# A change to a kernel

A Trainium2 kernel in raw Bass. Each change is traced through the code before it is run; then its result is given, and at the end why.

## The inputs

From the reference program:

~~~python
kernel_name = 'mk_gnn_ffn_d2_gnn_r8_4d6b20'
~~~

The reference program's inputs, by name, type and shape:

~~~text
x: float32 [1250, 512]
src: int32 [21250]
dst: int32 [21250]
L0_gnn_W: float32 [512, 512]
L0_gnn_b: float32 [512]
L0_gnn_gamma: float32 [512]
L0_gnn_beta: float32 [512]
L0_ffn_Wq: float32 [512, 1024]
L0_ffn_bq: float32 [1024]
L0_ffn_keys: float32 [8, 2, 256, 64]
L0_ffn_w_down: float32 [65536, 512]
L0_ffn_w_up: float32 [65536, 512]
L1_gnn_W: float32 [512, 512]
L1_gnn_b: float32 [512]
L1_ffn_W: float32 [8, 512, 512]
~~~

## The kernel

This version passes the check below. Parts that the changes do not touch are left out, as marked.

~~~python
from contextlib import ExitStack
import numpy as np
import concourse.bass as bass
from concourse import mybir
F32 = mybir.dt.float32
F16 = mybir.dt.float16
I32 = mybir.dt.int32
I16 = mybir.dt.int16
U32 = mybir.dt.uint32
ALU = mybir.AluOpType
ACT = mybir.ActivationFunctionType
AX = mybir.AxisListType
P = 128
N = 1250
D = 512
E = 21250
NT = -(-N // P)
# ... lines 18 to 20 left out
H = 8
NK = 256
HK = H * 8
# ... lines 24 to 34 left out
CODES = NT * WIN
# ... lines 36 to 43 left out
HALVES = {9 + i: (i // 2, i % 2) for i in range(2 * EARLY)}
PART_AFTER = {w: p for w, (p, half) in HALVES.items() if half}
# ... lines 46 to 53 left out
GS = 2
SHARES = 2
NG = HK // GS
RING = 10
SPARE = P - LAST
HELD = -(-LAST // SPARE)
WIDTH = -(-HK // (HELD + 1))
OWN = HELD * WIDTH
GUESTS = HK - OWN
NG_LAST = OWN // GS
GROUPS = (NT - 1) * NG + NG_LAST
# ... lines 65 to 69 left out
LATE_AT = XR - PER_ROUND
MOST = (NPAD + BINS * (P - 1)) // P
FIRST_ROUND = 1
ROUNDS = FIRST_ROUND + -(-(MOST - EARLY_TILES) // PER_ROUND)
FEWEST = FIRST_ROUND + -(-(NT - EARLY_TILES) // PER_ROUND)
SLOTS = EARLY_TILES + (ROUNDS - FIRST_ROUND) * PER_ROUND
PLACES = BINS * NT + PER_ROUND
BATCHES = [(0, 4), (4, 7), (7, NT)]
SCALES_AFTER = {4: 0, 7: 1}
PLACED_AFTER = {5: 0}
CLEARS = -(-PLACES * ROW // NPAD)
WIDE = [(0, 512), (512, 512), (1024, NPAD - 1024)]
NU = NT
class Places:
# ... lines 84 to 90 stand in the diff
        self.finds = [s + s_lag + m_lag + 1 for s in scores]
        self.sums, self.best, self.place, self.codes = sums, sums + 1, sums + 2, sums + 3
        self.match, self.rows, self.index, self.exps, self.softmax = sums + 4, sums + 5, sums + 6, sums + 5, sums + 11
# ... lines 94 to 100 stand in the diff
GATHER, GATHERED, WEIGHT, WEIGHTED = 18, 20, 25, 27
SECOND = Places(-28, -23, -21, -18, 2, [-16, -12, -8, -4], 4, [2 * h - 8 for h in range(H)], 3, 2, 14)
def at_search(i, g):
    return [(i + a, FINAL if i + a == NT - 1 else (None, FIRST, SECOND, STEADY)[min(i + a, 3)], g - NG * (a - 1)) for a in (1, 2, 3) if i + a < NT and (a < 3 or i + a > 2)]
def groups_of(i):
    return NG if i < NT - 1 else NG_LAST
class AfterTile:
    def __init__(self, i):
        self.add, self.flip, self.stats, self.root, self.copy, self.inv = (9, 10, 10, 11, 12, 14) if i < NT - 1 else (8, 9, 9, 10, 11, 12)
        self.times = [14, 15, 16, 17] if i < NT - 1 else [12, 12, 13, 13]
        self.keep = 20 if i < NT - 1 else 14
UNIT_TILES = [(0, 1), (2, 3), (4, 5), (6, 7), (8, 9)]
PAIRED = 4
TWO_BANKS = (PAIRED - 1) * NU + 4
UNIT_MM, UNIT_ADD, WIDEN = {}, {}, {}
for p_ in range(PAIRED):
    step_, add_ = (5, 6) if p_ < PAIRED - 1 else (3, 4)
    for u_ in range(NU):
        m_ = (2 * p_ + 2) * NG + 22 + step_ * u_
# ... lines 120 to 122 left out
SCALED = {(2 * PAIRED) * NG + 28 + 3 * u_: u_ for u_ in range(NU)}
BEGUN = {(NT - 1) * NG + 23 + u_: u_ for u_ in range(3)}
for q_ in range(3):
    WIDEN[(NT - 1) * NG + (15, 19, 21)[q_]] = 3 * PAIRED + q_
# ... lines 127 to 138 left out
def lay_out(nc, ctx, k):
    def sb(name, cols, dt=F32, rows=P):
        return ctx.enter_context(nc.sbuf_tensor(name, [rows, cols], dt))
# ... lines 142 to 238 left out
    k.deg = sb("deg", 3 * NT)
    k.dsq = sb("dsq", 3 * NT)
# ... lines 241 to 256 left out
    k.best = sb("best", HK)
# ... lines 258 to 265 left out
    k.sm = sb("sm", HK)
    k.ex = k.sm
    k.ssum = sb("ssum", 2 * H)
    k.prob = sb("prob", 2 * HK)
    k.inner = sb("inner", HK)
# ... lines 271 to 298 left out
    def ps(name, cols, dt=F32):
        return ctx.enter_context(nc.psum_tensor(name, [P, cols], dt))
# ... lines 301 to 310 left out
    k.slot = [k.big[:, s * 1024:(s + 1) * 1024] for s in range(16)]
    k.slot += [k.AT[:, NT * NPAD // 2 + s * 1024:NT * NPAD // 2 + (s + 1) * 1024] for s in range(RING * GS - 16)]
    k.few = k.AT[:, 0:NT * NPAD // 2].bitcast(I16)
    k.few0 = k.wide[:, 0:NPAD // 2].bitcast(I16)
    k.Y = [banks[2], banks[5]]
    k.O = [k.tr[0][:, :], k.tr[1][:, :]]
    k.Yh = [banks[3], banks[4], banks[5], banks[1]]
# ... lines 318 to 324 left out
def program(nc, x_d, xt_d, src_d, dst_d, w0t_d, par_d, wq_d, keys_d, wdu_d, w1_d, b1_d, we_d, out_d):
    k = Net()
    with ExitStack() as ctx:
        k.nc = nc
        lay_out(nc, ctx, k)
        def sem(name):
            return ctx.enter_context(nc.semaphore(name))
# ... lines 332 to 379 left out
        k.dego_ready = sem("dego_ready")
        k.degosq_ready = sem("degosq_ready")
# ... lines 382 to 401 left out
        k.y_kept = sem("y_kept")
        k.sc_ready = sem("sc_ready")
# ... lines 404 to 406 left out
        k.y_hosted = sem("y_hosted")
# ... lines 408 to 429 left out
        k.exp_in = sem("exp_in")
        k.exp_done = sem("exp_done")
        k.prob_ready = sem("prob_ready")
        k.inner_ready = sem("inner_ready")
# ... lines 434 to 459 left out
        k.landed = [ctx.enter_context(nc.semaphore(f"landed{r}")) for r in range(RING)]
# ... lines 461 to 479 left out
def sync_program(sp, k):
    sp.wait_ge(k.edges_pre, 1)
    full, even = (NS - 1) * SPAN, EVEN * SPAN
    for c, d in enumerate((k.dst_d, k.src_d)):
        cols = slice(c * SPAN, (c + 1) * SPAN)
        sp.dma_start(k.ei[0:EVEN, cols], d[0:even].rearrange("(q n) -> q n", n=SPAN)).then_inc(k.edges_in, 16)
    for c, d in enumerate((k.dst_d, k.src_d)):
        cols = slice(c * SPAN, (c + 1) * SPAN)
# ... lines 488 to 515 left out
    sp.wait_ge(k.grp_done, GROUPS + RING)
# ... lines 517 to 531 left out
    landed = sp.snap(rounds * 16)
# ... lines 533 to 537 left out
    for r in range(XR):
        sp.wait_ge(k.stored[r], 16 if r < LATE_AT else landed)
        sp.sem_inc(k.finished, 1)
def pool_program(pool, k):
# ... lines 542 to 584 left out
    for t in range(NT):
# ... lines 586 to 589 left out
        pool.tensor_tensor(loops(t), loops(t), k.ident[:, :], ALU.subtract)
# ... lines 591 to 596 left out
    for i in range(NT):
        if i == 0:
            pool.wait_ge(k.cleared, 16 * CLEARS)
        for g in range(groups_of(i)):
            if g == 0:
                pool.wait_ge(k.idx_ready, i + SHARES if i else 1)
            if i == 0 and g and g % (NG // SHARES) == 0:
                pool.wait_ge(k.idx_ready, g // (NG // SHARES) + 1)
            n = i * NG + g
            r = n % RING
            pool.wait_ge(k.grp_done, n + 1)
            for s in range(GS):
                j = g * GS + s
                pool.indirect_dma_start(
                    out=k.slot[r * GS + s], out_offset=None, in_=k.wdu_d,
                    in_offset=bass.IndirectOffsetOnAxis(ap=k.idx[i % 2][:, j:j + 1], axis=0),
                ).then_inc(k.landed[r], 16)
# ... lines 614 to 642 left out
    pool.tensor_scalar(k.zxv[:, :, D + 2:ROW], k.ids.unsqueeze(2), -1.0, ID0, ALU.mult, ALU.add)
# ... lines 644 to 649 left out
    def store(m, r):
        pool.wait_ge(k.x4_done, m + 1)
        pool.sem_inc(k.x4_seen, 1)
# ... lines 653 to 673 left out
def column(eng, k, value, most):
    return k.nc.s_assert_within(eng.snap(value), 0, most,
                                skip_runtime_bounds_check_because="low <= row < NS, the looped row at most FIXED after it")
def XW_BANK(k, t):
    return k.banks[(3, 4, 5, 2)[t % 4]]
def act_program(act, k):
# ... lines 680 to 682 left out
    act.activation(k.iotaX, k.iotai[:, 0:P].unsqueeze(2).to_broadcast([P, P, BLOCK]), copy).then_inc(k.iota_ready, 1)
# ... lines 684 to 693 left out
    act.activation(k.wmean, k.banks[2], copy, scale=1.0 / D).then_inc(k.wmean_ready, 1)
# ... lines 695 to 701 left out
    def keep_xw(t):
# ... lines 703 to 705 left out
        else:
            act.activation(xw(t), XW_BANK(k, t), copy, scale=k.comb[:, t:t + 1]).then_inc(k.xw_ready, 1)
    def scale_early():
        act.wait_ge(k.coef_ready, 1)
        act.drain()
        for t in range(LATE):
            act.activation(xw(t), xw(t), copy, scale=k.comb[:, t:t + 1]).then_inc(k.xw_ready, 1)
    def roots():
        act.wait_ge(k.degs_ready, 1)
        act.activation(k.dsq[:, 0:2 * NT], k.deg[:, 0:2 * NT], ACT.Sqrt).then_inc(k.degsq_ready, 1)
        act.wait_ge(k.stats0, 1)
        act.activation(k.rs[:, 0:NT], k.mv[:, NT:2 * NT], ACT.Sqrt, bias=k.eps[:, :]).then_inc(k.sd0_ready, 1)
# ... lines 718 to 724 left out
    def row_sums(t):
# ... lines 726 to 730 left out
        act.activation(k.unused[t % 2 * 2], tile, copy, accum_out=k.rsum[:, t:t + 1]).then_inc(k.summed, 1)
        act.activation(k.unused[t % 2 * 2 + 1], tile, ACT.Square, bias=tile[:, 0:1], scale=-1.0,
                       accum_out=k.rsum[:, NT + t:NT + t + 1]).then_inc(k.summed, 1)
# ... lines 734 to 753 left out
    def row_roots(o):
        act.wait_ge(k.bnvar_ready, o + 2)
        act.activation(k.bsd[:, o:o + 2], k.bmv[:, FT + o:FT + o + 2], ACT.Sqrt, bias=k.eps[:, :]).then_inc(k.bnsd_ready, 1)
        table_of(ACT.Gelu, o + 1)
        act.wait_ge(k.bn_ready, o // 2 + 1)
    def gelu(o, i0, i1):
        piece = k.outT[:, o * NPAD + i0 * P:o * NPAD + i1 * P]
        act.activation(piece, piece, ACT.Gelu, bias=k.bsc[:, FT + o:FT + o + 1],
                       scale=k.bsc[:, o:o + 1]).then_inc(k.gelu_done, 1)
    table_of(ACT.Sqrt, 0)
# ... lines 764 to 766 left out
    table_of(ACT.Sqrt, 2)
# ... lines 768 to 771 left out
    table_of(ACT.Sqrt, 4)
    def y_root(i):
        act.wait_ge(k.yvar_ready, i + 1)
        act.activation(k.tsd[:, 0:1], k.tmv[:, 2:3], ACT.Sqrt, bias=k.eps[:, :]).then_inc(k.ysd_ready, 1)
    def x_root(i):
        act.wait_ge(k.xvar_ready, i + 1)
        act.activation(k.tsd[:, 1:2], k.tmv[:, 3:4], ACT.Sqrt, bias=k.eps[:, :]).then_inc(k.xsd_ready, 1)
    def copy_yT(i):
        act.wait_ge(k.yt_ready, i + 1)
        act.activation(k.yT[:, :], k.YT, copy).then_inc(k.yT_done, 1)
    def y_norm(i):
        act.wait_ge(k.yco_ready, i + 1)
        act.activation(k.y[:, :], k.x[:, i * D:(i + 1) * D], ACT.Identity, bias=k.yco[:, i % 2 * 2 + 1:i % 2 * 2 + 2],
                       scale=k.yco[:, i % 2 * 2:i % 2 * 2 + 1]).then_inc(k.y_ready, 1)
    def keep_y(i):
        if i >= 2:
            act.wait_ge(k.inner_ready, (i - 1) * NG)
# ... lines 789 to 792 left out
        act.activation(k.Y[i % 2], k.x[:, i * D:(i + 1) * D], ACT.Identity, bias=k.yco[:, i % 2 * 2 + 1:i % 2 * 2 + 2],
                       scale=k.yco[:, i % 2 * 2:i % 2 * 2 + 1]).then_inc(k.y_kept, 1)
    def tables():
# ... lines 796 to 799 left out
        act.activation(k.takes[:, LAST:P], k.ident[:, LAST:P], copy, scale=0.0)
        act.activation(k.hosts[:, :, 0:LAST], own.unsqueeze(1).to_broadcast([P, HELD, LAST]), copy, scale=0.0)
        act.activation(k.hosts[:, :, LAST:P], guests, copy)
        act.activation(k.both[:, :, 0:LAST], own.unsqueeze(1).to_broadcast([P, HELD, LAST]), copy)
# ... lines 804 to 807 left out
    def copy_q(i, c):
        act.wait_ge(k.q_ready, 4 * i + c + 1)
        if 2 * c + i * H >= 4:
            act.wait_ge(k.s_ready, i * H + 2 * c - 2)
        for h in (2 * c, 2 * c + 1):
            act.activation(k.qT[:, (h % 4) * P:(h % 4 + 1) * P], k.Q[:, (h % 4) * P:(h % 4 + 1) * P], ACT.Identity,
                           bias=k.par[:, 4 * FT + h:4 * FT + h + 1]).then_inc(k.qT_done, 1)
    def copy_scores(i, h):
# ... lines 816 to 818 left out
        act.activation(k.sc[h % 2].rearrange("p (c n) -> p c n", c=2), k.S[:, :, 0:NK], copy).then_inc(k.sc_ready, 1)
# ... lines 820 to 824 left out
            act.wait_ge(k.g_ready, units_through(q - 2) if q < LAST_WIDE - 1 else PAIRED * NU)
        for s, j in enumerate(UNIT_TILES[q // 3]):
            ins = act.activation(widened(k, q, s, n), k.few[:, j * NPAD + c0:j * NPAD + c0 + n], copy)
        ins.then_inc(k.wide_ready, 1)
    def scale_sums(t):
        act.wait_ge(k.g_used, (PAIRED - 1) * NU + t + 1)
        piece = k.agg1[:, t * D:(t + 1) * D]
        act.activation(piece, piece, copy, scale=k.dri[:, NT + t:NT + t + 1]).then_inc(k.sums_scaled, 1)
    def copy_xf(i):
        act.wait_ge(k.x2_flipped, i + 1)
        if i >= 3:
            act.wait_ge(k.g_ready, ((i - 3) // 2 + 1) * NU)
        act.activation(k.g[i % 3], k.TK[i % 2], copy).then_inc(k.xf_ready, 1)
    def keep_g(i):
# ... lines 839 to 846 stand in the diff
            y_root(i)
        if g == at.y_norm:
            y_norm(i)
        if g == at.y_copy:
            copy_yT(i)
        if g == at.y_keep and i < NT - 1:
            keep_y(i)
        if g in at.q_copy:
            copy_q(i, at.q_copy.index(g))
        if g in at.s_copy:
            copy_scores(i, at.s_copy.index(g))
        if g == at.exps:
            exps(i)
    def tile(i):
        for g in range(groups_of(i)):
            if i and g == AfterTile(i).root:
                x_root(i - 1)
            if i and g == AfterTile(i).copy:
                copy_xf(i - 1)
            if i and g == AfterTile(i).keep:
                keep_g(i - 1)
            for j, at, place in at_search(i, g):
                search_step(j, at, place)
            n = i * NG + g
            if n in WIDEN:
                widen(WIDEN[n])
            if n in SCALED:
                scale_sums(SCALED[n])
            if i == NT - 2 and g == TABLES:
                tables()
            if i == NT - 2 and g == ROUTED:
# ... lines 878 to 883 stand in the diff
                j = g * GS + s
                c = (n % DB) * GS + s
                to = k.ident[:, :] if i < NT - 1 else k.routes[:, j // WIDTH * P:(j // WIDTH + 1) * P]
                ins = act.activation(k.diag[:, c * P:(c + 1) * P], to, ACT.Relu,
                                     scale=k.inner[:, j:j + 1])
            ins.then_inc(k.diag_ready, 1)
    def first_scores(h):
        act.wait_ge(k.s_ready, h + 1)
        if h >= 4:
            act.wait_ge(k.topk_done, h - 3)
        act.activation(k.sc[h // 2 % 2].rearrange("p (c n) -> p c n", c=2), k.S[:, :, 0:NK], copy).then_inc(k.sc_ready, 1)
# ... lines 895 to 912 stand in the diff
    x_root(NT - 1)
    keep_g(NT - 1)
    def row_squares(t):
        less_mean = k.mv[:, t:t + 1]
        act.wait_ge(k.x3_done, t + 1)
        act.activation(less_mean, k.rsum[:, t:t + 1], copy, scale=-1.0 / D)
        act.drain()
        if t >= 2:
            act.wait_ge(k.var4_ready, t - 1)
        act.activation(k.squares[t % 2], k.zx[t][:, 0:D], ACT.Square, bias=less_mean,
                       accum_out=k.mv[:, NT + t:NT + t + 1]).then_inc(k.var4_ready, 1)
    for a, b in BATCHES:
        for t in range(a, b):
            row_squares(t)
        act.wait_ge(k.var4_ready, b)
        act.activation(k.rs[:, a:b], k.mv[:, NT + a:NT + b], ACT.Sqrt, bias=k.eps[:, :],
                       scale=1.0 / D).then_inc(k.sd4_ready, 1)
    def norm_z(m, part, r, landed):
        act.wait_ge(k.zn_ready, m)
        act.wait_ge(k.loaded[r], landed)
        act.activation(k.zn[part], k.xb[r][:, 0:D], ACT.Identity, bias=k.xb[r][:, D + 1:D + 2],
                       scale=k.xb[r][:, D:D + 1]).then_inc(k.zn_ready, 1)
# ... lines 935 to 947 left out
def dve_program(dve, k):
# ... lines 949 to 961 left out
    dve.tensor_reduce(k.mm[:, 0:1], ed, AX.X, ALU.min)
    dve.tensor_reduce(k.mm[:, 1:2], ed, AX.X, ALU.max)
    dve.drain()
    dve.tensor_tensor(ed, ed, md, ALU.subtract)
    dve.tensor_tensor(es, es, ms, ALU.subtract)
# ... lines 967 to 980 left out
    dve.tensor_reduce(k.mask, k.ident[:, :].rearrange("p (s c) -> p c s", c=4), AX.X, ALU.add)
    def one_hots(out, codes, n, block):
        cols = slice(block * BLOCK, (block + 1) * BLOCK)
        return dve.tensor_tensor(out[:, 0:n, cols], codes[:, cols].unsqueeze(1).to_broadcast([P, n, BLOCK]),
                                 k.iotaX[:, 0:n, :], ALU.is_equal)
    def histogram_hots():
        dve.wait_ge(k.edgeT_done, 4)
        for block in range(4):
            cols = slice(block * BLOCK, (block + 1) * BLOCK)
            dve.tensor_tensor(k.lo_hot[block].rearrange("p g s c -> p s g c"),
                              k.lo16[:, cols].rearrange("p (g c) -> p g c", c=4).unsqueeze(1).to_broadcast([P, WIN, BLOCK // 4, 4]),
                              k.iotaX[:, 0:WIN, :].rearrange("p s (g c) -> p s g c", c=4), ALU.is_equal)
            dve.tensor_tensor(k.hi_hot[block], k.hi16[:, cols].unsqueeze(1).to_broadcast([P, NW, BLOCK]),
                              k.iotaX[:, 0:NW, :], ALU.is_equal)
            dve.drain().then_inc(k.hist_ready, 1)
    def centered(f):
        dve.wait_ge(k.wmean_ready, 1)
        rows = k.w0[:, f * D:(f + 1) * D]
        dve.tensor_tensor(rows, rows, k.wmean, ALU.subtract).then_inc(k.wc_dve, 1)
    dve.wait_ge(k.lowT_ready, 1)
    lo, hi, ln, pos = (k.lh[:, c:c + 1] for c in range(4))
    dve.tensor_reduce(lo, k.acc[0][0:NW, 0:NS], AX.X, ALU.min)
    dve.tensor_reduce(hi, k.acc[0][0:NW, NS:2 * NS], AX.X, ALU.max)
# ... lines 1004 to 1008 left out
    dve.tensor_tensor(ln, hi, lo, ALU.subtract)
# ... lines 1010 to 1034 left out
    def row_moments():
# ... lines 1036 to 1039 left out
        dve.tensor_tensor(k.roff[:, 0:NT].unsqueeze(2), k.mv[:, 0:NT].unsqueeze(2), firsts, ALU.subtract)
# ... lines 1041 to 1043 left out
        dve.scalar_tensor_tensor(k.mv[:, NT:2 * NT], k.rsum[:, NT:2 * NT], 1.0 / D, k.roff[:, NT:2 * NT], ALU.mult, ALU.subtract)
        dve.drain().then_inc(k.stats0, 1)
    def marks(w, first, words, later):
# ... lines 1047 to 1050 left out
        for row in range(FIXED):
            for c in range(2):
                ins = dve.tensor_scalar(k.fixed[w % 3][2 * row + c], k.iota,
                                        k.key[:, 2 * row + c:KEYS][:, bass.ds(base, 1)], -float(CODES * w),
                                        ALU.subtract, ALU.is_equal)
# ... lines 1056 to 1058 left out
        with dve.Fori(first, end) as row:
            col = column(dve, k, (row + shift) * 2, 2 * (NS - 1))
            half = dve.snap((row & 1) * (2 * CODES))
            dve.wait_ge(k.looped_used, row + 1)
            for c in range(2):
                ins = dve.tensor_scalar(k.looped[:, c * CODES:][:, bass.ds(half, CODES)], k.iota,
                                        k.key[:, 2 * FIXED + c:KEYS][:, bass.ds(col, 1)],
                                        -float(CODES * w), ALU.subtract, ALU.is_equal)
# ... lines 1067 to 1080 left out
    def residual(t):
        tile = k.x[:, t * D:(t + 1) * D]
        dve.tensor_scalar(tile, tile, k.pq[:, t:t + 1], k.pq[:, NT + t:NT + t + 1], ALU.mult, ALU.subtract)
    def out_degrees(n, t0, t1):
        c0, cols, _ = DEGREES[n]
        dve.tensor_reduce(k.degout[:, n * NT + t0:n * NT + t1],
                          k.AT[:, t0 * NPAD:t1 * NPAD].rearrange("p (j c) -> p j c", c=NPAD)[:, :, c0:c0 + cols], AX.X, ALU.add)
# ... lines 1088 to 1093 left out
    dve.tensor_tensor(prod, k.tr[0][:, 0:4 * NW].rearrange("p (h c) -> p h c", c=4),
                      k.mask.unsqueeze(1).to_broadcast([P, NW, 4]), ALU.mult)
    dve.drain()
    dve.tensor_reduce(k.hs, prod, AX.X, ALU.add)
# ... lines 1098 to 1100 left out
    dve.tensor_scalar(k.deg[:, 0:NT], k.tr[1][:, 0:NT], 1.0, None, ALU.add)
    dve.tensor_scalar(k.deg[:, NT:2 * NT], k.tr[1][:, 0:NT], 1.0, None, ALU.max)
# ... lines 1103 to 1106 left out
    dve.reciprocal(k.dri[:, 0:2 * NT], k.dsq[:, 0:2 * NT])
    dve.wait_ge(k.sd0_ready, 1)
    dve.reciprocal(k.rs[:, NT:2 * NT], k.rs[:, 0:NT])
# ... lines 1110 to 1134 left out
    def row_scales(o):
        rows, shifts = slice(o, o + 2), slice(FT + o, FT + o + 2)
# ... lines 1137 to 1140 left out
        dve.tensor_tensor(k.bnm[:, rows], bias, k.bnm[:, rows], ALU.subtract)
        dve.wait_ge(k.bnsd_ready, o // 2 + 1)
        dve.reciprocal(k.bsd[:, rows], k.bsd[:, rows])
# ... lines 1144 to 1159 left out
    dve.tensor_scalar(k.deg[:, 2 * NT:3 * NT], k.degout[:, 0:NT], -1.0, 1.0, ALU.add, ALU.max)
    dve.drain().then_inc(k.dego_ready, 1)
# ... lines 1162 to 1172 left out
    def y_stats(i):
        dve.bn_stats(k.tst[:, 0:6], k.x[:, i * D:(i + 1) * D])
        dve.drain()
        dve.bn_aggr(k.tmv[:, 0:4:2], k.tst[:, 0:6]).then_inc(k.yvar_ready, 1)
    def y_inv(i):
        dve.wait_ge(k.ysd_ready, i + 1)
        inv = k.yco[:, i % 2 * 2:i % 2 * 2 + 1]
        dve.reciprocal(inv, k.tsd[:, 0:1])
        dve.drain()
        dve.scalar_tensor_tensor(k.yco[:, i % 2 * 2 + 1:i % 2 * 2 + 2], k.tmv[:, 0:1], -1.0, inv, ALU.mult,
                                 ALU.mult).then_inc(k.yco_ready, 1)
    def x_add(i):
        dve.wait_ge(k.grp_done, i * NG + groups_of(i) + RING)
# ... lines 1186 to 1192 left out
    def x_inv(i):
        dve.wait_ge(k.xsd_ready, i + 1)
        dve.reciprocal(k.tsd[:, 3:4], k.tsd[:, 1:2])
        dve.drain()
        dve.tensor_tensor(k.hco[:, 0:1], k.tsd[:, 3:4], k.dri[:, i + 2 * NT:i + 2 * NT + 1], ALU.mult).then_inc(k.hco_ready, 1)
    def center_w1():
        dve.wait_ge(k.share_psum, 1)
        for f in range(FT):
            dve.tensor_tensor(k.w1[f], k.w1[f], k.G[0], ALU.subtract).then_inc(k.w1_centred, 1)
# ... lines 1202 to 1209 left out
    def maxes(i, h):
        dve.wait_ge(k.sc_ready, i * H + h + 1)
# ... lines 1212 to 1219 left out
    def sums():
        dve.drain()
        shape = [P, H, 8, 8]
        t1 = k.top[:, 0:HK].rearrange("p (h a) -> p h a", h=H).unsqueeze(3).to_broadcast(shape)
        t2 = k.top[:, HK:2 * HK].rearrange("p (h b) -> p h b", h=H).unsqueeze(2).to_broadcast(shape)
        dve.tensor_tensor(k.all.rearrange("p (h a b) -> p h a b", h=H, a=8), t1, t2, ALU.add)
        dve.tensor_copy(k.topf[:, :], k.topi[:, :])
    def best():
        dve.drain()
        for h in range(H):
            dve.max(k.best[:, h * 8:h * 8 + 8], k.all[:, h * 64:(h + 1) * 64])
    def place():
        dve.drain()
        for h in range(H):
            dve.max_index(k.pos[:, h * 8:h * 8 + 8], k.best[:, h * 8:h * 8 + 8], k.all[:, h * 64:(h + 1) * 64])
    def codes():
        dve.drain()
        best = k.best[:, :].rearrange("p (h a) -> p h a", a=8)
        dve.tensor_tensor(k.sm[:, :].rearrange("p (h a) -> p h a", a=8), best,
                          best[:, :, 0:1].to_broadcast([P, H, 8]), ALU.subtract).then_inc(k.exp_in, 1)
# ... lines 1240 to 1243 left out
    def match():
        dve.drain()
        dve.tensor_tensor(k.pickh.rearrange("p (j a) -> p j a", a=8),
                          k.posf[:, :].unsqueeze(2).to_broadcast([P, 2 * HK, 8]),
                          k.iota8h[:, :].unsqueeze(1).to_broadcast([P, 2 * HK, 8]), ALU.is_equal)
    def rows():
        dve.drain()
        pick4 = k.pickh.rearrange("p (h j a) -> p h j a", h=2 * H, a=8)
        dve.tensor_tensor(pick4, pick4, k.topf[:, :].rearrange("p (h a) -> p h a", a=8).unsqueeze(2)
                          .to_broadcast([P, 2 * H, 8, 8]), ALU.mult)
    def index(i):
        dve.drain()
        dve.tensor_reduce(k.iab[:, :], k.pickh.rearrange("p (j a) -> p j a", a=8), AX.X, ALU.add)
        dve.drain()
        if i < NT - 1:
            dve.scalar_tensor_tensor(k.idx[i % 2][:, :], k.iab[:, 0:HK], float(NK), k.iab[:, HK:2 * HK],
                                     ALU.mult, ALU.add).then_inc(k.idx_ready, 1)
        else:
# ... lines 1262 to 1268 stand in the diff
        dve.reciprocal(k.ssum[:, H:2 * H], k.ssum[:, 0:H])
        dve.drain()
        dve.tensor_tensor(k.prob[:, (i % 2) * HK:(i % 2 + 1) * HK].rearrange("p (h a) -> p h a", a=8), ex,
                          k.ssum[:, H:2 * H].unsqueeze(2).to_broadcast([P, H, 8]), ALU.mult)
        dve.drain()
        if i == NT - 1:
            dve.sem_inc(k.weights_known, 1)
    def keep_rows():
        dve.wait_ge(k.rows_psum, 1)
        dve.tensor_copy(k.idx[(NT - 1) % 2][:, 0:OWN], k.gather_psum).then_inc(k.idx_ready, 1)
    def keep_weights():
        dve.wait_ge(k.weights_psum, 1)
        dve.tensor_copy(k.prob[:, (NT - 1) % 2 * HK:(NT - 1) % 2 * HK + OWN], k.weight_psum).then_inc(k.weights_kept, 1)
        dve.drain()
    def search_step(i, at, g):
        if g == at.y_stats:
            y_stats(i)
        if g == at.y_inv:
            y_inv(i)
        if g in at.maxes:
            maxes(i, at.maxes.index(g))
        if g in at.finds:
            finds(i, at.finds.index(g))
        if g == at.sums:
            sums()
        if g == at.best:
            best()
        if g == at.place:
            place()
        if g == at.codes:
            codes()
        if g == at.match:
            match()
        if g == at.rows:
            rows()
        if g == at.index:
# ... lines 1305 to 1312 stand in the diff
            if i and g == AfterTile(i).stats:
                x_stats(i - 1)
            if i and g == AfterTile(i).inv:
                x_inv(i - 1)
            if n in UNIT_ADD:
                add_unit(UNIT_ADD[n])
            if n - LATER_ADD in LATER:
                add_gelu(LATER[n - LATER_ADD])
            if n == W1_CENTRED:
# ... lines 1322 to 1346 stand in the diff
        for c in range(2):
            dve.max(k.top[:, c * HK + h * 8:c * HK + h * 8 + 8], both[:, c * NK:(c + 1) * NK])
        dve.drain()
        for c in range(2):
            ins = dve.max_index(k.topi[:, c * HK + h * 8:c * HK + h * 8 + 8],
                                k.top[:, c * HK + h * 8:c * HK + h * 8 + 8], both[:, c * NK:(c + 1) * NK])
        ins.then_inc(k.topk_done, 1)
        h = h + 1
        dve.wait_ge(k.s_ready, h + 1)
        for c in range(2):
            dve.max(k.top[:, c * HK + h * 8:c * HK + h * 8 + 8], k.S1[c])
        dve.drain()
        for c in range(2):
            ins = dve.max_index(k.topi[:, c * HK + h * 8:c * HK + h * 8 + 8],
                                k.top[:, c * HK + h * 8:c * HK + h * 8 + 8], k.S1[c])
        ins.then_inc(k.topk_done, 1)
    def first_part(b):
        hh = H // SHARES
        at, n = b * hh * 8, hh * 8
        heads = slice(at, at + n)
        dve.drain()
        shape = [P, hh, 8, 8]
        every = k.all[:, b * hh * 64:(b + 1) * hh * 64]
        t1 = k.top[:, at:at + n].rearrange("p (h a) -> p h a", h=hh).unsqueeze(3).to_broadcast(shape)
        t2 = k.top[:, HK + at:HK + at + n].rearrange("p (h b) -> p h b", h=hh).unsqueeze(2).to_broadcast(shape)
        dve.tensor_tensor(every.rearrange("p (h a b) -> p h a b", h=hh, a=8), t1, t2, ALU.add)
        rows_of = k.topf[:, 2 * at:2 * (at + n)]
        dve.tensor_copy(rows_of.rearrange("p (c j) -> p c j", c=2),
                        k.topi[:, :].rearrange("p (c j) -> p c j", c=2)[:, :, heads])
        dve.drain()
        for h in range(b * hh, (b + 1) * hh):
            dve.max(k.best[:, h * 8:h * 8 + 8], k.all[:, h * 64:(h + 1) * 64])
        dve.drain()
        for h in range(b * hh, (b + 1) * hh):
            dve.max_index(k.pos[:, h * 8:h * 8 + 8], k.best[:, h * 8:h * 8 + 8], k.all[:, h * 64:(h + 1) * 64])
        dve.drain()
        places = slice(2 * at, 2 * (at + n))
        dve.tensor_scalar(k.posab[:, 2 * at:2 * at + n], k.pos[:, heads], 3, None, ALU.logical_shift_right)
        dve.tensor_scalar(k.posab[:, 2 * at + n:2 * (at + n)], k.pos[:, heads], 7, None, ALU.bitwise_and)
        dve.drain()
        dve.tensor_copy(k.posf[:, places], k.posab[:, places])
        dve.drain()
        marked = k.pickh[:, 8 * 2 * at:8 * 2 * (at + n)]
        dve.tensor_tensor(marked.rearrange("p (j a) -> p j a", a=8),
                          k.posf[:, places].unsqueeze(2).to_broadcast([P, 2 * n, 8]),
                          k.iota8h[:, :].unsqueeze(1).to_broadcast([P, 2 * n, 8]), ALU.is_equal)
        dve.drain()
        marked4 = marked.rearrange("p (h j a) -> p h j a", h=2 * hh, a=8)
        dve.tensor_tensor(marked4, marked4, rows_of.rearrange("p (h a) -> p h a", a=8).unsqueeze(2)
                          .to_broadcast([P, 2 * hh, 8, 8]), ALU.mult)
        dve.drain()
        dve.tensor_reduce(k.iab[:, places], marked.rearrange("p (j a) -> p j a", a=8), AX.X, ALU.add)
        dve.drain()
        dve.scalar_tensor_tensor(k.idx[0][:, heads], k.iab[:, 2 * at:2 * at + n], float(NK),
                                 k.iab[:, 2 * at + n:2 * (at + n)], ALU.mult, ALU.add).then_inc(k.idx_ready, 1)
    y_stats(0)
# ... lines 1403 to 1422 stand in the diff
    dve.tensor_tensor(lt8, k.iota8[:, :].unsqueeze(1).to_broadcast([P, BINS, BINS]),
                      k.iota8[:, :].unsqueeze(2).to_broadcast([P, BINS, BINS]), ALU.is_lt)
    x_add(NT - 1)
    x_stats(NT - 1)
    x_inv(NT - 1)
    dve.drain()
    def row_scales(n):
        a, b = BATCHES[n]
        dve.wait_ge(k.sd4_ready, n + 1)
        inv = k.zxv[:, a:b, D:D + 1]
        less_mean = k.mv[:, a:b].unsqueeze(2)
        dve.reciprocal(inv, k.rs[:, a:b].unsqueeze(2))
        dve.tensor_tensor(k.z0[:, a:b].unsqueeze(2), k.zxv[:, a:b, 0:1], less_mean, ALU.add)
        dve.drain()
        dve.tensor_tensor(k.z0[:, a:b].unsqueeze(2), k.z0[:, a:b].unsqueeze(2), inv, ALU.mult)
        dve.tensor_tensor(k.zxv[:, a:b, D + 1:D + 2], less_mean, inv, ALU.mult)
        dve.drain()
    def binned(a, b, firsts):
        gtb = k.gtb.rearrange("p (t b) -> p t b", t=NT)[:, a:b, :]
        dve.tensor_tensor(gtb, k.bins[:, :].unsqueeze(1).to_broadcast([P, b - a, BINS - 1]),
                          firsts.to_broadcast([P, b - a, BINS - 1]), ALU.is_lt)
        dve.drain()
        dve.tensor_reduce(k.mem[:, a:b], gtb, AX.X, ALU.add)
        dve.drain()
        dve.tensor_tensor(k.sel.rearrange("p (t b) -> p t b", t=NT)[:, a:b, :],
                          k.iota8[:, :].unsqueeze(1).to_broadcast([P, b - a, BINS]),
                          k.mem[:, a:b].unsqueeze(2).to_broadcast([P, b - a, BINS]), ALU.is_equal).then_inc(k.sel_ready, 1)
    def placed(n):
# ... lines 1451 to 1455 left out
        dve.tensor_reduce(k.posn[:, a:b], rank.rearrange("p (t b) -> p t b", b=BINS), AX.X, ALU.add)
# ... lines 1457 to 1461 left out
    def scaled(n):
        a, b = BATCHES[n]
        row_scales(n)
        binned(a, b, k.z0[:, a:b].unsqueeze(2))
    for t in range(NT):
# ... lines 1467 to 1470 left out
        dve.scalar_tensor_tensor(k.zx[t][:, 0:D], k.F[t % 6], k.dri[:, NT + t:NT + t + 1],
                                 k.x[:, t * D:(t + 1) * D], ALU.mult, ALU.add,
                                 accum_out=k.rsum[:, t:t + 1]).then_inc(k.x3_done, 1)
# ... lines 1474 to 1483 left out
    dve.tensor_tensor(cmp_, k.RK[1][:, 0:BINS].unsqueeze(2).to_broadcast([P, BINS, NT]),
                      k.thr[:, :].unsqueeze(1).to_broadcast([P, BINS, NT]), ALU.is_gt)
    dve.drain()
    dve.tensor_reduce(k.tiles, cmp_, AX.X, ALU.add)
    dve.drain()
    dve.tensor_tensor(lt8, lt8, k.tiles.unsqueeze(1).to_broadcast([P, BINS, BINS]), ALU.mult)
    dve.drain()
    dve.tensor_reduce(k.base, lt8, AX.X, ALU.add)
    dve.drain()
    cmps = k.cmps.rearrange("p (m b) -> p m b", m=SLOTS)
    dve.tensor_tensor(cmps, k.base.unsqueeze(1).to_broadcast([P, SLOTS, BINS]),
                      k.iotas.unsqueeze(2).to_broadcast([P, SLOTS, BINS]), ALU.is_le)
    dve.drain()
    dve.tensor_reduce(k.binf, cmps, AX.X, ALU.add)
    dve.drain()
    dve.tensor_tensor(cmps, cmps, k.base.unsqueeze(1).to_broadcast([P, SLOTS, BINS]), ALU.mult)
# ... lines 1500 to 1502 left out
    dve.tensor_reduce(k.begins, cmps, AX.X, ALU.max)
    dve.drain()
    dve.scalar_tensor_tensor(k.ati, k.at, -float(NT), k.begins, ALU.add, ALU.subtract)
# ... lines 1506 to 1512 left out
    dve.tensor_reduce(k.fullf, k.begun, AX.X, ALU.add)
# ... lines 1514 to 1516 left out
    def finish(m, part, r, stored):
        if stored is not None:
# ... lines 1519 to 1533 left out
def pe_program(pe, k):
# ... lines 1535 to 1555 left out
        ins = pe.transpose(k.acc[0][0:NW, c * NS:(c + 1) * NS], k.ov[:, (2 + c) * NW:(3 + c) * NW],
                           k.ident[0:NS, 0:NS])
# ... lines 1558 to 1593 left out
    def window(w, first, words, later):
# ... lines 1595 to 1607 left out
        with pe.Fori(first, end) as row:
            col = column(pe, k, (row + shift) * 2, 2 * (NS - 1))
            half = pe.snap((row & 1) * (2 * CODES))
            pe.wait_ge(k.looped_ready, row + 1)
            for c in range(2):
                ins = chunk(w, col, 2 * FIXED + c, k.looped[:, c * CODES:][:, bass.ds(half, CODES)], False, False)
# ... lines 1614 to 1640 left out
    pe.sem_inc(k.looped_used, 2)
# ... lines 1642 to 1655 left out
    for w in range(6, NW):
# ... lines 1657 to 1663 left out
        if w in HALVES:
            p, half = HALVES[w]
            part(p, range(half * NT // 2, (half + 1) * NT // 2))
    for w in range(NW, 9 + 2 * EARLY):
        p, half = HALVES[w]
        part(p, range(half * NT // 2, (half + 1) * NT // 2))
# ... lines 1670 to 1688 left out
    def flip_y(i):
        pe.wait_ge(k.y_ready, i + 1)
        for f in range(FT):
            ins = pe.transpose(k.YT[:, f * P:(f + 1) * P], k.y[:, f * P:(f + 1) * P], ident)
        ins.then_inc(k.yt_ready, 1)
    def queries(i, c):
        pe.wait_ge(k.yT_done, i + 1)
        if c:
            pe.wait_ge(k.qT_done, i * H + 2 * c)
        for h in (2 * c, 2 * c + 1):
            for f in range(FT):
                ins = pe.matmul(k.Q[:, (h % 4) * P:(h % 4 + 1) * P],
                                k.wq[:, f * H * P + h * P:f * H * P + (h + 1) * P],
                                k.yT[:, f * P:(f + 1) * P], start=(f == 0), stop=(f == FT - 1))
        ins.then_inc(k.q_ready, 1)
    def scores(i, h):
        pe.wait_ge(k.qT_done, i * H + h + 1)
        if i * H + h:
            pe.wait_ge(k.sc_ready, i * H + h)
        for c in range(2):
            half = slice(64 * c, 64 * c + 64)
            ins = pe.matmul(k.S[:, c, 0:NK], k.qT[half, (h % 4) * P:(h % 4 + 1) * P],
                            k.keys[half, h * NK:(h + 1) * NK], start=True, stop=True)
# ... lines 1712 to 1728 left out
        ins = pe.matmul(k.TK[i % 2], k.g[i % 3][:, f * P:(f + 1) * P], k.w1[f], start=(f == 0), stop=(f == FT - 1))
# ... lines 1730 to 1736 left out
    def unit(n):
# ... lines 1738 to 1742 left out
        if n == TWO_BANKS:
            pe.wait_ge(k.inner_ready, (NT - 1) * NG)
# ... lines 1745 to 1759 left out
    def host_y(places):
        pe.wait_ge(k.inner_ready, (NT - 2) * NG)
        pe.wait_ge(k.sc_ready, NT * H)
        for h in places:
            ins = pe.matmul(k.Yh[h], k.both[:, h, :], k.y[:, :], start=True, stop=True)
        ins.then_inc(k.y_hosted, 1)
    def host_rows():
# ... lines 1767 to 1770 left out
        for h in range(HELD):
            ins = pe.matmul(k.gather_psum[:, h * WIDTH:(h + 1) * WIDTH], k.hosts[:, h, :], rows[:, HK - WIDTH:HK],
                            start=False, stop=(h == HELD - 1))
        ins.then_inc(k.rows_psum, 1)
    def host_weights():
        weights = k.prob[:, (NT - 1) % 2 * HK:((NT - 1) % 2 + 1) * HK]
        pe.wait_ge(k.weights_known, 1)
        pe.matmul(k.weight_psum, k.takes, weights[:, 0:OWN], start=True, stop=False)
        for h in range(HELD):
            ins = pe.matmul(k.weight_psum[:, (h + 1) * WIDTH - GUESTS:(h + 1) * WIDTH], k.hosts[:, h, :], weights[:, OWN:HK],
# ... lines 1781 to 1794 left out
    def search_step(i, at, g):
        if g == at.y_flip:
            flip_y(i)
        if g in at.queries:
            queries(i, at.queries.index(g))
        if g in at.scores:
            scores(i, at.scores.index(g))
    def tile(i):
        for g in range(groups_of(i)):
            for j, at, place in at_search(i, g):
                search_step(j, at, place)
            n = i * NG + g
# ... lines 1807 to 1830 left out
            for s in range(GS):
                row = k.slot[(n % RING) * GS + s][:, D:2 * D]
                c = ((n % DB) * GS + s) * P
                ins = pe.matmul(k.O[i % 2], k.diag[:, c:c + P], row,
                                start=(g == 0 and s == 0), stop=(g == groups_of(i) - 1 and s == GS - 1))
            ins.then_inc(k.grp_done, 1)
    pe.sem_inc(k.grp_done, RING)
    def first_scores(h):
        pe.wait_ge(k.qT_done, h + 1)
        if h == 1:
            pe.wait_ge(k.x1_done, 4)
        elif h % 2:
            pe.wait_ge(k.topk_done, h - 1)
        elif h:
            pe.wait_ge(k.sc_ready, h // 2)
        for c in range(2):
            half = slice(64 * c, 64 * c + 64)
            ins = pe.matmul(k.S1[c] if h % 2 else k.S[:, c, 0:NK], k.qT[half, (h % 4) * P:(h % 4 + 1) * P],
                            k.keys[half, h * NK:(h + 1) * NK], start=True, stop=True)
        ins.then_inc(k.s_ready, 1)
    unread(k.YT, k.wq[:, 0:D], 3)
    flip_y(0)
    for c in range(4):
# ... lines 1854 to 1861 stand in the diff
    for f in range(FT):
        times_w1(NT - 1, f)
    def earlier(n, tiles, begin):
        b = BATCHES[n][1]
        for t in tiles:
            c = max(BATCHES[n][0], t + 1)
            ins = pe.matmul(k.RK[0][:, c * BINS:b * BINS].rearrange("p (t b) -> p t b", b=BINS), k.ones1,
                            k.sel[:, t * BINS:(t + 1) * BINS].unsqueeze(1).to_broadcast([P, b - c, BINS]),
                            start=begin and t == 0, stop=(t == b - 2))
        return ins
    def ranks(n):
        a, b = BATCHES[n]
        if n:
# ... lines 1875 to 1908 left out
    def expert(m, part, freed, then):
# ... lines 1910 to 1912 left out
        if freed is not None:
# ... lines 1914 to 1916 left out
        if then is not None:
# ... lines 1918 to 1955 left out
~~~

## The check

Each version is built for the chip and then run in the instruction-level simulator with its race detector on. The run must end, and the outputs must be finite and agree with the reference within bounds. A version can fail by a data race, a semaphore race, a deadlock, NaN or inf, wrong values, a read of memory that it has not written, or a refusal by the build. The simulator fills memory that was never written with NaN and refuses most reads of bytes that still belong to an earlier tile.

## Change 1, to the kernel above

~~~diff
--- before.py
+++ after.py
@@ -84,7 +84,7 @@
     def __init__(self, y_stats, y_inv, y_norm, y_copy, y_keep, queries, q_lag, scores, s_lag, m_lag, sums):
         self.y_stats, self.y_root, self.y_inv, self.y_norm, self.y_flip = y_stats, y_stats, y_inv, y_norm, y_norm
         self.y_copy, self.y_keep = y_copy, y_keep
-        self.queries, self.q_copy = queries, [q + q_lag for q in queries]
+        self.queries, self.q_copy = queries, [None if q is None else q + q_lag for q in queries]
         self.scores = scores
         self.s_copy = [s + s_lag for s in scores]
         self.maxes = [s + s_lag + m_lag for s in scores]
@@ -94,7 +94,8 @@
 STEADY = Places(-36, -32, -32, -28, 2, [8 * c - 28 for c in range(4)], 4, [4 * h - 24 for h in range(H)], 4, 3, 13)
 LATER = {2 + 3 * i: 4 + i for i in range(NT - 4)}
 W1_MEANS, W1_CENTRED, LATER_ADD = NG + 3, NG + 6, 3
-FIRST = Places(-6, -4, -3, -1, 1, [0, 2, 6, 8], 1, [2 * h + 2 for h in range(H)], 1, 1, 19)
+FIRST = Places(None, None, None, None, 1, [None, None, 6, 8], 1, [2 * h + 2 for h in range(H)], 1, 1, 19)
+FIRST_GROUPS, HALF_GROUPS = (2, 4), NG // SHARES
 FINAL = Places(-36, -32, -32, -28, 2, [8 * c - 28 for c in range(4)], 4, [4 * h - 24 for h in range(H)], 4, 3, 13)
 FINAL.codes, FINAL.match, FINAL.rows, FINAL.index = 15, 16, 16, 17
 TABLES, ROUTES, ROUTED, HOSTS, LAST_HOST = 1, 4, 7, 12, 28
@@ -839,8 +840,12 @@
         act.wait_ge(k.g_psum, i + 1)
         act.wait_ge(k.hco_ready, i + 1)
         act.activation(k.g[i % 3], k.TK[i % 2], copy, scale=k.hco[:, 0:1]).then_inc(k.g_kept, 1)
+    def first_exps(b):
+        half = slice(b * HK // SHARES, (b + 1) * HK // SHARES)
+        act.wait_ge(k.exp_in, b + 1)
+        act.activation(k.ex[:, half], k.sm[:, half], ACT.Exp).then_inc(k.exp_done, 1)
     def exps(i):
-        act.wait_ge(k.exp_in, i + 1)
+        act.wait_ge(k.exp_in, i + SHARES)
         act.activation(k.ex[:, :], k.sm[:, :], ACT.Exp).then_inc(k.exp_done, 1)
     def search_step(i, at, g):
         if g == at.y_root:
@@ -878,6 +883,8 @@
                 keep_routes()
             if i == NT - 1 and g == 0:
                 act.wait_ge(k.routes_ready, 1)
+            if n == FIRST_GROUPS[1]:
+                first_exps(1)
             act.wait_ge(k.inner_ready, n + 1)
             act.wait_ge(k.grp_done, n + 1 - DB + RING)
             for s in range(GS):
@@ -895,18 +902,21 @@
     y_root(0)
     y_norm(0)
     copy_yT(0)
+    y_root(1)
+    act.wait_ge(k.dego_ready, 1)
+    act.activation(k.dsq[:, 2 * NT:3 * NT], k.deg[:, 2 * NT:3 * NT], ACT.Sqrt).then_inc(k.degosq_ready, 1)
+    y_norm(1)
     for c in range(4):
         copy_q(0, c)
         if c == 3:
+            copy_yT(1)
             gelu(2, 4, NT)
             gelu(3, 4, NT)
         first_scores(2 * c)
+    for c in range(2):
+        copy_q(1, c)
     keep_y(0)
-    exps(0)
-    act.wait_ge(k.dego_ready, 1)
-    act.activation(k.dsq[:, 2 * NT:3 * NT], k.deg[:, 2 * NT:3 * NT], ACT.Sqrt).then_inc(k.degosq_ready, 1)
-    for g in range(FIRST.y_root, 0):
-        search_step(1, FIRST, g)
+    first_exps(0)
     for i in range(NT):
         tile(i)
     copy_xf(NT - 1)
@@ -1262,7 +1272,7 @@
             dve.scalar_tensor_tensor(k.iab[:, 0:HK], k.iab[:, 0:HK], float(NK), k.iab[:, HK:2 * HK],
                                      ALU.mult, ALU.add).then_inc(k.rows_known, 1)
     def softmax(i):
-        dve.wait_ge(k.exp_done, i + 1)
+        dve.wait_ge(k.exp_done, i + SHARES)
         ex = k.ex[:, :].rearrange("p (h a) -> p h a", a=8)
         dve.tensor_reduce(k.ssum[:, 0:H], ex, AX.X, ALU.add)
         dve.drain()
@@ -1305,8 +1315,25 @@
             index(i)
         if g == at.softmax:
             softmax(i)
+    def products(i, g):
+        n = i * NG + g
+        r = n % RING
+        if g == 0:
+            if i < NT - 1:
+                dve.wait_ge(k.y_kept, i + 1)
+            else:
+                dve.wait_ge(k.y_hosted, 2)
+        dve.wait_ge(k.landed[r], (n // RING + 1) * (16 * GS))
+        for s in range(GS):
+            j = g * GS + s
+            row = k.slot[r * GS + s][:, 0:D]
+            ins = dve.tensor_tensor_reduce(
+                out=row, in0=row, in1=k.Y[i % 2] if i < NT - 1 else k.Yh[j // WIDTH],
+                scale=k.prob[:, (i % 2) * HK + j:(i % 2) * HK + j + 1], scalar=0.0, op0=ALU.mult, op1=ALU.add,
+                accum_out=k.inner[:, j:j + 1])
+        ins.then_inc(k.inner_ready, 1)
     def tile(i):
-        for g in range(groups_of(i)):
+        for g in range(0 if i else FIRST_GROUPS[1], groups_of(i)):
             n = i * NG + g
             if i and g == AfterTile(i).add:
                 x_add(i - 1)
@@ -1322,25 +1349,11 @@
                 center_w1()
             for j, at, place_ in at_search(i, g):
                 search_step(j, at, place_)
-            r = n % RING
             if i == NT - 2 and g == GATHERED:
                 keep_rows()
             if i == NT - 2 and g == WEIGHTED:
                 keep_weights()
-            if g == 0:
-                if i < NT - 1:
-                    dve.wait_ge(k.y_kept, i + 1)
-                else:
-                    dve.wait_ge(k.y_hosted, 2)
-            dve.wait_ge(k.landed[r], (n // RING + 1) * (16 * GS))
-            for s in range(GS):
-                j = g * GS + s
-                row = k.slot[r * GS + s][:, 0:D]
-                ins = dve.tensor_tensor_reduce(
-                    out=row, in0=row, in1=k.Y[i % 2] if i < NT - 1 else k.Yh[j // WIDTH],
-                    scale=k.prob[:, (i % 2) * HK + j:(i % 2) * HK + j + 1], scalar=0.0, op0=ALU.mult, op1=ALU.add,
-                    accum_out=k.inner[:, j:j + 1])
-            ins.then_inc(k.inner_ready, 1)
+            products(i, g)
     def first_pair(h):
         dve.wait_ge(k.sc_ready, h // 2 + 1)
         both = k.sc[h // 2 % 2]
@@ -1403,20 +1416,43 @@
     y_inv(0)
     for i in range(1, 4):
         add_gelu(i)
-    for b in range(SHARES):
-        first_pair(4 * b)
-        first_pair(4 * b + 2)
-        first_part(b)
-    sums_of = k.best[:, :].rearrange("p (h a) -> p h a", a=8)
-    dve.tensor_tensor(k.sm[:, :].rearrange("p (h a) -> p h a", a=8), sums_of,
-                      sums_of[:, :, 0:1].to_broadcast([P, H, 8]), ALU.subtract).then_inc(k.exp_in, 1)
-    dve.sem_inc(k.sc_ready, H // 2)
-    softmax(0)
+    dve.drain()
+    y_stats(1)
+    y_inv(1)
     dve.wait_ge(k.degosq_ready, 1)
     dve.reciprocal(k.dri[:, 2 * NT:3 * NT], k.dsq[:, 2 * NT:3 * NT])
-    dve.drain()
-    for g in range(FIRST.y_stats, 0):
-        search_step(1, FIRST, g)
+    def first_softmax(b):
+        hh = H // SHARES
+        half = slice(b * hh * 8, (b + 1) * hh * 8)
+        ex = k.ex[:, half].rearrange("p (h a) -> p h a", a=8)
+        dve.wait_ge(k.exp_done, b + 1)
+        dve.tensor_reduce(k.ssum[:, b * hh:(b + 1) * hh], ex, AX.X, ALU.add)
+        dve.drain()
+        dve.reciprocal(k.ssum[:, H + b * hh:H + (b + 1) * hh], k.ssum[:, b * hh:(b + 1) * hh])
+        dve.drain()
+        dve.tensor_tensor(k.prob[:, half].rearrange("p (h a) -> p h a", a=8), ex,
+                          k.ssum[:, H + b * hh:H + (b + 1) * hh].unsqueeze(2).to_broadcast([P, hh, 8]), ALU.mult)
+        dve.drain()
+    def less_best(b):
+        half = slice(b * HK // SHARES, (b + 1) * HK // SHARES)
+        sums_of = k.best[:, half].rearrange("p (h a) -> p h a", a=8)
+        dve.tensor_tensor(k.sm[:, half].rearrange("p (h a) -> p h a", a=8), sums_of,
+                          sums_of[:, :, 0:1].to_broadcast([P, H // SHARES, 8]), ALU.subtract).then_inc(k.exp_in, 1)
+    first_pair(0)
+    first_pair(2)
+    first_part(0)
+    less_best(0)
+    first_pair(4)
+    first_softmax(0)
+    for g in range(FIRST_GROUPS[0]):
+        products(0, g)
+    first_pair(6)
+    dve.sem_inc(k.sc_ready, H // 2)
+    for g in range(*FIRST_GROUPS):
+        products(0, g)
+    first_part(1)
+    less_best(1)
+    first_softmax(1)
     for i in range(NT):
         tile(i)
     lt8 = k.lt8.rearrange("p (a b) -> p a b", a=BINS)
@@ -1854,8 +1890,9 @@
         queries(0, c)
         first_scores(2 * c)
         first_scores(2 * c + 1)
-    for g in range(FIRST.y_flip, 0):
-        search_step(1, FIRST, g)
+    flip_y(1)
+    for c in range(2):
+        queries(1, c)
     for i in range(NT):
         tile(i)
     flip_x2(NT - 1)
~~~

### Trace

1. The hunks in order.
 - `Places`: `q_copy` keeps None.
 - Constants: `FIRST` loses its y steps and its first two query steps. `FIRST_GROUPS = (2, 4)` and `HALF_GROUPS = 16` are new.
 - ACT: `first_exps(b)` works on halves of `sm`/`ex` with `exp_in` and `exp_done`, and `exps` now waits `i + SHARES`.
 - ACT `tile`: `first_exps(1)` is called at n == 4.
 - ACT prologue: `y_root(1)`, the out-degree Sqrt, `y_norm(1)`, `copy_yT(1)`, `copy_q(1, 0..1)`, `keep_y(0)`, `first_exps(0)`.
 - DVE `softmax`: `exp_done` threshold `i + SHARES`.
 - DVE `products` is split out of `tile`, and `tile(0)` starts at g = 4.
 - DVE prologue: `y_stats(1)`/`y_inv(1)` early, then halves of softmax interleaved with groups 0..3.
 - PE prologue: `flip_y(1)`, `queries(1, 0..1)`.

2. None in `Places`. `q_copy` becomes [None, None, 7, 9]. `g in at.q_copy` with an integer g never matches None, and `index(7)` is still 2, so c = 2 as before. Tile 1's c = 0 and 1 are issued once, in the prologue. `FIRST.y_root` and `FIRST.y_flip` are None and never match. No step is doubled.

3. Does DVE lose steps by starting tile 0 at g = 4? NG = HK // GS = 64 // 2 = 32. `FIRST.maxes` is 2h + 2 + 1 + 1, so first 4. `SECOND` is taken at place g − 32, and its `y_stats` −28 falls at g = 4. `STEADY` is taken at g − 64, first −36 at g = 28. The first `LATER` addition is at n = 5. Nothing falls at g = 0..3, so no step is lost.

4. Early `y_stats(1)`. `tmv` column 2 is read by ACT in `y_root(0)`, and `y_inv(0)` waits `ysd_ready` 1 before `y_stats(1)` is issued. The added `dve.drain()` covers DVE's own reads. `y_root(1)` waits `yvar_ready` 2, which follows the read of `tsd` in `y_inv(0)` behind that drain. On ACT, `y_norm(1)` overwrites `k.y` after `copy_yT(0)`, whose `yt_ready` 1 says that the transposes have read it. These orders hold.

5. Is there a cycle around `degosq_ready`? The `dego_ready` increment stands earlier in the DVE stream than `y_stats(0)`. ACT does the Sqrt before `y_norm(1)`, and `y_norm(1)` needs `yco_ready` 2, which DVE gives before it waits for `degosq_ready`. The chain runs forward.

6. ACT `copy_yT(1)` at c == 3 waits `yt_ready` 2. PE reaches `flip_y(1)` after `first_scores(7)`, which needs `topk_done` 6. DVE gives that with `first_pair(0)`, `(2)` and `(4)`, needing `sc_ready` 3, and ACT has issued `first_scores(0)`, `(2)` and `(4)` by then. `first_softmax(0)` comes later on DVE. PE moves on, so this wait ends.

7. Queries of tile 1. PE saw `qT_done` 8 in `first_scores(7)`, so all of `Q` was copied. `queries(1, 1)` waits `qT_done` 10. `copy_q(1, 0)` needs `s_ready` 6 and `copy_q(1, 1)` needs 8, both reached after `first_scores(7)`. These close.

8. DVE groups 0..3. `first_softmax(0)` waits `exp_done` 1 from `first_exps(0)`, which needs `exp_in` 1 from `less_best(0)`, already issued. Groups 0..3 use columns 0..7 of `prob`, inside the first half (0..31). The gathers need `idx_ready` 1 from `first_part(0)`. `keep_y(0)` has lines left out, and the banks of `S1` are not printed, so a conflict of `S1` with `O[0]` or `Y[1]` cannot be settled here.

9. `sc_ready`: ACT adds 4, `first_pair(6)` waits 4, then DVE adds 4. PE's `scores(1, 0)` at g = 2 waits 8. The increment stands after products 0 and 1, which need no later PE step. `copy_scores(1, 0)` on ACT at g = 3 then gets `s_ready` 9. ACT's diag steps 0..3 wait `inner_ready` 1..4, all given by DVE's prologue products. ACT therefore can reach g = 4.

10. ACT at tile 0, g = 4 in code order. First come the search steps, only later `if n == FIRST_GROUPS[1]: first_exps(1)`. `at_search(0, 4)` yields (1, FIRST, 4) and (2, SECOND, 4 − 32 = −28); a = 3 gives (3, STEADY, −60). FIRST's place 4 matches no ACT step, as `s_copy` is 3, 5, .... For SECOND, `Places(-28, -23, ...)` sets `y_root = y_stats = -28`, so `y_root(2)` is issued: `act.wait_ge(k.yvar_ready, i + 1)`, that is, 3.

11. Who gives `yvar_ready` 3? The printed increments are in `y_stats`: `y_stats(0)` gives 1 and `y_stats(1)` gives 2. `y_stats(2)` is SECOND's step −28 on DVE, in `tile(0)` at g = 4. DVE enters `tile(0)` only after `first_softmax(1)`, which begins with `dve.wait_ge(k.exp_done, b + 1)`, that is, 2.

12. Who gives `exp_done` 2? `first_exps(0)` gave 1. The next is `first_exps(1)`, on ACT, behind `y_root(2)` in the same g = 4 iteration. ACT waits for DVE's `y_stats(2)`; DVE waits for ACT's `first_exps(1)`. Could another increment free either side? `exps(1)` also adds to `exp_done`, but much later on ACT; no other `y_stats` call precedes. Both engines take their streams in order; the Trainium skill's VectorE and ScalarE queues are strict FIFO, so neither can pass its wait. The cycle is closed on every schedule.

13. Was it there before? Formerly DVE's `softmax(0)` stood before all of tile 0, and ACT's `exps(0)` before all of tile 0, so `y_stats(2)` at g = 4 met `y_root(2)` at g = 4 freely. The new position of `first_exps(1)` after the search steps creates the cycle.

14. The other engines follow. PE waits for diag of group 4, and pool stops once its ring of 10 is full. Semaphore thresholds of later tiles (`exp_in` 3, `exp_done` 3 for tile 1) are consistent but never reached.

15. Weighing: the possible `S1` bank conflict rests on unprinted layout, while the ACT/DVE cycle at tile 0, group 4 rests on printed lines and holds on every schedule. The forecast is a deadlock with ACT at `yvar_ready` ≥ 3 and DVE at `exp_done` ≥ 2.

Verdict before the run: it deadlocks (chance of passing: 4 in 100).

### Result

The version deadlocked.

~~~text
DeadlockException: Deadlock detected!
simulate(): machine quiescent with 33 timeline(s) still parked — deadlock:
  core 0 I-109: parked on SemWait { wait: SyncWait { sync_type: semaphore, id: 195, ant_name: Some("q_ready"), wait_mode: sem_ge_imm, wait_value: Some(40), wait_reg: None }, receive_overhead_ns: 0 }
  core 0 I-16225: parked on SemWait { wait: SyncWait { sync_type: semaphore, id: 204, ant_name: Some("diag_ready"), wait_mode: sem_ge_imm, wait_value: Some(5), wait_reg: None }, receive_overhead_ns: 29 }
  core 0 I-3102: parked on SemWait { wait: SyncWait { sync_type: semaphore, id: 188, ant_name: Some("yvar_ready"), wait_mode: sem_ge_imm, wait_value: Some(3), wait_reg: None }, receive_overhead_ns: 8 }
[cut]
~~~

## Trying a fix

Steps 10 to 12 found it: `yvar_ready` 3 is ACT's wait in `y_root(2)`, before `first_exps(1)`. `diag_ready` 5 is PE's wait for group 4. `q_ready` 40 is a later tile's count. DVE's `exp_done` 2 line is likely in the cut part. `first_exps(1)` must precede the search steps.

~~~diff
--- before.py
+++ after.py
@@ -871,4 +871,6 @@
             if i and g == AfterTile(i).keep:
                 keep_g(i - 1)
+            if i == 0 and g == FIRST_GROUPS[1]:
+                first_exps(1)
             for j, at, place in at_search(i, g):
                 search_step(j, at, place)
@@ -884,6 +886,4 @@
             if i == NT - 1 and g == 0:
                 act.wait_ge(k.routes_ready, 1)
-            if n == FIRST_GROUPS[1]:
-                first_exps(1)
             act.wait_ge(k.inner_ready, n + 1)
             act.wait_ge(k.grp_done, n + 1 - DB + RING)
~~~

After diag group 3, ACT waits only for `exp_in` 2, which DVE gives after its four groups and `first_part(1)`. Then `exp_done` 2 frees DVE, `y_stats(2)` follows, and `y_root(2)` passes. Counts are unchanged. The risk is a race that the deadlock hid: group 0's matmul into `O[0]` or `keep_y(1)` into `Y[1]` may now meet DVE's `S1` reads in `first_pair(6)`. Those banks and guards are not printed, so the chance stays moderate. Chance of passing: 68 in 100.

The patched version passed the check.

The run confirms that `first_exps(1)` at the head of group 4 lets both engines go on, a cure; the patched version was not run on a chip. The pass does not show which left-out guards order the `S1` reads. The forecast's "Those banks and guards are not printed" is wrong for `O[0]` and `Y[1]`: `k.O = [k.tr[0][:, :], k.tr[1][:, :]]` and `k.Y = [banks[2], banks[5]]` are printed; the banks of `S1` are not. Nor did the deadlock hide that risk: in the deadlocked run PE is parked on `diag_ready` 5, so `keep_y(1)`, group 0's matmul and `first_pair(6)` all stand ahead of the parked waits, and the patch does not change their order. No part of the change is given up. `HALF_GROUPS` stays unused.

## Why change 1 failed

An increment queued on an engine behind a wait cannot help to meet that wait. The rule comes from the code, with the Trainium skill's strict FIFO for ScalarE and VectorE. Before the change, `exps(0)` and `softmax(0)` both stood in the prologues, ahead of every search step of tile 0. A chip would hang too by that order; not run.

The trace in hindsight. Steps 10 to 12 decided it and hold. Step 1 is loose, since `FIRST` keeps its `y_keep` at 1. The DVE park of step 15 is not among the printed lines. Steps 8 and 9 leaned on left-out lines of `keep_y` and `copy_scores`. As to the `S1` bank doubt of step 8, the patched version keeps those accesses and the race detector raised nothing, which says nothing about a chip.

To carry over. When a step is moved out of a prologue into an engine's loop, check which waits now stand before it, in that loop iteration or an earlier one, and whether any of their increments stands, directly or through other engines, behind a wait for the moved step.
